# Router logits in the steady FFN loop: column-tiled strips with padded weights, an SBUF copy and a PE transpose, with new semaphores and a shared PSUM bank

A Trainium2 kernel in raw Bass, reviewed for correctness before it was run.

## The reference

~~~python
import numpy as np
import jax
import jax.numpy as jnp
def _softmax(x, axis=-1):
    return jax.nn.softmax(x, axis=axis)
def _gelu(x):
    return jax.nn.gelu(x, approximate=True)
def _silu(x):
    return jax.nn.silu(x)
def _sigmoid(x):
    return jax.nn.sigmoid(x)
def _layernorm(x, axis=-1, eps=1e-05):
    m = jnp.mean(x, axis=axis, keepdims=True)
    v = jnp.var(x, axis=axis, keepdims=True)
    return (x - m) / jnp.sqrt(v + eps)
def _scatter_add(tgt, idx, src, axis=0):
    return tgt.at[idx].add(src)
def _segment_sum(src, seg, n):
    return jax.ops.segment_sum(src, seg, n)
kernel_name = 'mk_macaron_d1_jaxref_r8_06feff'
def setup_inputs(seed: int=0):
    np.random.seed(seed)
    _w = jnp.asarray
    def _L0_attn_setup():
        import jax, jax.numpy as jnp
        import numpy as np
        B, S, D = (4, 256, 128)
        key = jax.random.key(seed)
        k1, k2, k3, k4 = jax.random.split(key, 4)
        x = jax.random.normal(k1, (B, S, D), dtype=jnp.float32)
        Qw = jax.random.normal(k2, (D, D), dtype=jnp.float32) / 40
        Kw = jax.random.normal(k3, (D, D), dtype=jnp.float32) / 40
        Vw = jax.random.normal(k4, (D, D), dtype=jnp.float32) / 40
        return {'x': x, 'Qw': Qw, 'Kw': Kw, 'Vw': Vw}
    _L0_attn_in = _L0_attn_setup()
    def _L0_ffn_setup():
        import jax, jax.numpy as jnp
        import numpy as np
        H = 128
        I = 64
        IS = 128
        E = 16
        G = 4
        TOPK_G = 2
        TOPK = 4
        SCALE = 2.5
        B, S = (2, 128)
        def _relu2(x):
            r = jax.nn.relu(x)
            return r * r
        def _route(scores, bias_corr):
            T = scores.shape[0]
            s_choice = scores + bias_corr
            gs = s_choice.reshape(T, G, E // G)
            group_scores = jnp.sum(jax.lax.top_k(gs, 2)[0], axis=-1)
            gidx = jax.lax.top_k(group_scores, TOPK_G)[1]
            gmask = jnp.sum(jax.nn.one_hot(gidx, G, dtype=scores.dtype), axis=1)
            smask = jnp.repeat(gmask, E // G, axis=1)
            masked = jnp.where(smask > 0, s_choice, 0.0)
            topk_idx = jax.lax.top_k(masked, TOPK)[1]
            topk_w = jnp.take_along_axis(scores, topk_idx, axis=1)
            topk_w = topk_w / (jnp.sum(topk_w, axis=-1, keepdims=True) + 1e-20)
            topk_w = topk_w * SCALE
            return (topk_idx, topk_w)
        key = jax.random.key(seed)
        ks = jax.random.split(key, 8)
        sd = 0.02
        return {'hidden_states': jax.random.normal(ks[0], (B, S, H), jnp.float32), 'Wg': jax.random.normal(ks[1], (E, H), jnp.float32) * sd, 'bias_corr': jax.random.normal(ks[2], (E,), jnp.float32) * 0.01, 'W1': jax.random.normal(ks[3], (E, I, H), jnp.float32) * sd, 'W2': jax.random.normal(ks[4], (E, H, I), jnp.float32) * sd, 'Ws1': jax.random.normal(ks[5], (IS, H), jnp.float32) * sd, 'Ws2': jax.random.normal(ks[6], (H, IS), jnp.float32) * sd}
    _L0_ffn_in = _L0_ffn_setup()
    _d = {'L0_attn_x': _L0_attn_in['x'], 'L0_attn_Qw': _L0_attn_in['Qw'], 'L0_attn_Kw': _L0_attn_in['Kw'], 'L0_attn_Vw': _L0_attn_in['Vw'], 'L0_ffn_Wg': _L0_ffn_in['Wg'], 'L0_ffn_bias_corr': _L0_ffn_in['bias_corr'], 'L0_ffn_W1': _L0_ffn_in['W1'], 'L0_ffn_W2': _L0_ffn_in['W2'], 'L0_ffn_Ws1': _L0_ffn_in['Ws1'], 'L0_ffn_Ws2': _L0_ffn_in['Ws2']}
    _x0 = _d['L0_attn_x']
    _d['L0_attn_x'] = jax.random.normal(jax.random.fold_in(jax.random.key(seed), 1), (8, 1024, 128), dtype=_x0.dtype)
    del _x0
    return _d
def reference(L0_attn_x, L0_attn_Qw, L0_attn_Kw, L0_attn_Vw, L0_ffn_Wg, L0_ffn_bias_corr, L0_ffn_W1, L0_ffn_W2, L0_ffn_Ws1, L0_ffn_Ws2):
    def _L0_attn_ref(x, Qw, Kw, Vw):
        import jax, jax.numpy as jnp
        import numpy as np
        B, S, D = (4, 256, 128)
        Q = x @ Qw
        K = x @ Kw
        V = x @ Vw
        d = x.shape[-1]
        S_len = x.shape[-2]
        mask = jnp.where(jnp.tril(jnp.ones((S_len, S_len), dtype=x.dtype)) == 0, -jnp.inf, 0.0).astype(x.dtype)
        scores = jnp.einsum('bqd,bkd->bqk', Q, K) / jnp.sqrt(jnp.asarray(d, x.dtype))
        scores = scores + mask
        attn = jax.nn.softmax(scores, axis=-1)
        return jnp.einsum('bqk,bkd->bqd', attn, V)
    def _L0_ffn_ref(hidden_states, Wg, bias_corr, W1, W2, Ws1, Ws2):
        import jax, jax.numpy as jnp
        import numpy as np
        H = 128
        I = 64
        IS = 128
        E = 16
        G = 4
        TOPK_G = 2
        TOPK = 4
        SCALE = 2.5
        B, S = (2, 128)
        def _relu2(x):
            r = jax.nn.relu(x)
            return r * r
        def _route(scores, bias_corr):
            T = scores.shape[0]
            s_choice = scores + bias_corr
            gs = s_choice.reshape(T, G, E // G)
            group_scores = jnp.sum(jax.lax.top_k(gs, 2)[0], axis=-1)
            gidx = jax.lax.top_k(group_scores, TOPK_G)[1]
            gmask = jnp.sum(jax.nn.one_hot(gidx, G, dtype=scores.dtype), axis=1)
            smask = jnp.repeat(gmask, E // G, axis=1)
            masked = jnp.where(smask > 0, s_choice, 0.0)
            topk_idx = jax.lax.top_k(masked, TOPK)[1]
            topk_w = jnp.take_along_axis(scores, topk_idx, axis=1)
            topk_w = topk_w / (jnp.sum(topk_w, axis=-1, keepdims=True) + 1e-20)
            topk_w = topk_w * SCALE
            return (topk_idx, topk_w)
        b, s, h = hidden_states.shape
        flat = hidden_states.reshape(-1, h)
        T = flat.shape[0]
        logits = flat.astype(jnp.float32) @ Wg.T
        scores = jax.nn.sigmoid(logits)
        topk_idx, topk_w = _route(scores, bias_corr)
        topk_w = topk_w.astype(hidden_states.dtype)
        cw = jnp.zeros((T, E), flat.dtype)
        cw = cw.at[jnp.arange(T)[:, None], topk_idx].add(topk_w)
        hid = _relu2(jnp.einsum('th,eih->eti', flat, W1))
        y = jnp.einsum('eti,ehi->eth', hid, W2)
        out = jnp.einsum('eth,te->th', y, cw)
        shared = _relu2(flat @ Ws1.T) @ Ws2.T
        return (out + shared).reshape(b, s, h)
    x = L0_attn_x
    x = x + 0.5 * _L0_ffn_ref(_layernorm(x, axis=-1), L0_ffn_Wg, L0_ffn_bias_corr, L0_ffn_W1, L0_ffn_W2, L0_ffn_Ws1, L0_ffn_Ws2)
    x = x + _L0_attn_ref(_layernorm(x, axis=-1), L0_attn_Qw, L0_attn_Kw, L0_attn_Vw)
    x = x + 0.5 * _L0_ffn_ref(_layernorm(x, axis=-1), L0_ffn_Wg, L0_ffn_bias_corr, L0_ffn_W1, L0_ffn_W2, L0_ffn_Ws1, L0_ffn_Ws2)
    return x
_drawn_inputs = setup_inputs
def setup_inputs(seed=0):
    import zlib
    import numpy as np
    out = dict(_drawn_inputs(seed))
    spreads = {}
    factors = {'L0_attn_Qw': 8.0,
     'L0_attn_Kw': 8.0,
     'L0_ffn_Wg': 5.266,
     'L0_ffn_bias_corr': 8.0,
     'L0_ffn_W1': 4.971,
     'L0_ffn_W2': 4.53,
     'L0_ffn_Ws1': 4.378,
     'L0_ffn_Ws2': 3.979}
    for name, (base, spread) in spreads.items():
        noise = np.random.default_rng([zlib.crc32(name.encode()), seed]).standard_normal(out[name].shape)
        drawn = base * np.exp(spread * noise) if base else spread * noise
        out[name] = jnp.asarray(drawn.astype(out[name].dtype))
    for name, factor in factors.items():
        out[name] = (out[name] * factor).astype(out[name].dtype)
    return out
~~~

## The kernel before

This version passed the check below.

Parts that the change does not touch are left out, as marked.

~~~python
import itertools
from contextlib import ExitStack
import concourse.bass as bass
from concourse import mybir
F32 = mybir.dt.float32
F32R = mybir.dt.float32r
BF16 = mybir.dt.bfloat16
I32 = mybir.dt.int32
ALU = mybir.AluOpType
ACT = mybir.ActivationFunctionType
AX = mybir.AxisListType
P = 128
LN_EPS = 1e-5
TOPK_G = 2
TOPK = 4
N_GRP = 4
ROUTE_SCALE = 2.5
ROUTE_EPS = 1e-20
ABSENT = -3.0e38
PICKED = 3.4028234663852886e38
RSQRT_GUESS = 0x5f3759df
MASKED = -1.0e30
class FfnSems:
    def __init__(self, sem, tag):
        self.stat = sem(tag + "stat")
        self.var_done = sem(tag + "var_done")
        self.rstd_done = sem(tag + "rstd_done")
        self.shift_done = sem(tag + "shift_done")
        self.xn_done = sem(tag + "xn_done")
        self.xn2_done = sem(tag + "xn2_done")
        self.xnT_done = sem(tag + "xnT_done")
        self.xf_done = sem(tag + "xf_done")
        self.xhi_done = sem(tag + "xhi_done")
        self.xlo_done = sem(tag + "xlo_done")
        self.lg_done = sem(tag + "lg_done")
        self.sig_done = sem(tag + "sig_done")
        self.denom_done = sem(tag + "denom_done")
        self.score_done = sem(tag + "score_done")
        self.route = sem(tag + "route")
        self.bias_done = sem(tag + "bias_done")
        self.wsum_done = sem(tag + "wsum_done")
        self.norm_done = sem(tag + "norm_done")
        self.scw_done = sem(tag + "scw_done")
        self.scwT_done = sem(tag + "scwT_done")
        self.wT_done = sem(tag + "wT_done")
        self.w_stored = sem(tag + "w_stored")
        self.w_loaded = [[sem(f"{tag}w_loaded{u}_{half}") for half in range(2)] for u in range(2)]
        self.up_done = sem(tag + "up_done")
        self.s_done = sem(tag + "s_done")
        self.sq_done = sem(tag + "sq_done")
# ... lines 51 to 77 left out
def macaron_kernel(nc, x, Qw, Kw, Vw, Wg, bias_corr, W1, W2, Ws1, Ws2, out):
    B, S, D = x.shape
    E, I, _ = W1.shape
    NT = B * S // P
    TG = 4
    GT = TG * P
    NG = NT // TG
    F = E * I + Ws1.shape[0]
    NCH = F // P
    NC = E * I // P
    QT = S // P
    EG = E // N_GRP
    UN = 2
    AHEAD = 4
    HB = 3
    RING = 6
    WHOLE = (5,)
    PREP = 4
    PR = 4
    PADT = 3 * TG
# ... lines 98 to 100 left out
    scratch = nc.dram_tensor("scratch", [2, NG, E, GT], F32, kind="Internal").ap()
    with ExitStack() as ctx:
        def sb(name, shape, dt=F32):
            return ctx.enter_context(nc.sbuf_tensor(name, shape, dt))
        def sem(name):
            return ctx.enter_context(nc.semaphore(name))
        x_sb = sb("x_sb", [P, NT + PADT, D])
        w_raw = sb("w_raw", [P, 2 * NCH * P])
        w1_raw = w_raw[:, 0:NCH * P].rearrange("p (c n) -> p c n", n=P)
        w2_raw = w_raw[:, NCH * P:].rearrange("p (c n) -> p c n", n=P)
        qk_raw = sb("qk_raw", [P, 2, D])
        wg_raw = sb("wg_raw", [E, D])
        w1_hi = sb("w1_hi", [P, NCH, P], F32R)
        w1_lo = sb("w1_lo", [P, NCH, P], F32R)
        w2_hi = sb("w2_hi", [P, NCH, D], F32R)
        w2_lo = sb("w2_lo", [P, NCH, D], F32R)
        w2_f = sb("w2_f", [P, len(WHOLE), D])
        wgT = sb("wgT", [P, E])
        qkT = sb("qkT", [P, 2, P])
        m_hi = sb("m_hi", [P, P], F32R)
        m_f = sb("m_f", [P, P])
        m_lo = sb("m_lo", [P, P], F32R)
        vw = sb("vw", [P, D])
        bias_bc = sb("bias_bc", [P, E])
        ident = sb("ident", [P, P])
        identb = sb("identb", [P, P], BF16)
        maskb = sb("maskb", [P, P], BF16)
        tick = sb("tick", [P, 3])
        neg_half = sb("neg_half", [P, QT])
        warm = sb("warm", [P, QT])
        bn = sb("bn", [P, QT, 6])
        powers = sb("powers", [P, 2 * TG])
        roots = sb("roots", [P, 2 * TG])
# ... lines 134 to 139 left out
        xn = sb("xn", [P, TG, D])
        x_f = sb("x_f", [P, UN, GT])
        x_hi = sb("x_hi", [P, UN, GT], F32R)
        x_lo = sb("x_lo", [P, UN, GT], F32R)
        scores = sb("scores", [P, UN, TG, E])
        inv_u = sb("inv_u", [P, TG, E])
        inv_w = sb("inv_w", [P, TG, E])
# ... lines 147 to 155 left out
        RT_COLS = 5 * TG * E + 2 * TG * N_GRP + E + 2 * TG + TG
# ... lines 157 to 170 left out
        q_hi = [x_hi[:].rearrange("p u n -> p (u n)"), shared_r[:, 0:S]]
        q_lo = [x_lo[:].rearrange("p u n -> p (u n)"), shared_r[:, S:2 * S]]
        nmax = sb("nmax", [P, UN, QT])
        rsum = sb("rsum", [P, UN, QT])
        rinv = sb("rinv", [P, 2, QT // 2])
        prob = shared[:].rearrange("p (r n) -> p r n", r=PR)
        HQ = QT // 2
        pT = [w_raw[:, 0:HQ * HQ * P].rearrange("p (k q) -> p k q", k=HQ),
              wb[:, 1].rearrange("p c n -> p (c n)")[:, 0:QT * HQ * P].rearrange("p (k q) -> p k q", k=QT)]
        uT = s_sb[:, AHEAD:AHEAD + 2, :]
        psum = ctx.enter_context(nc.psum_tensor("psum", [P, 8, 512], F32))
        up_ps = [psum[:, b, :] for b in range(HB)]
        o_ps = [psum[:, 3, :], psum[:, 4, :]]
        tr_ps = psum[:, 5, :]
        lg_ps = psum[:, 6, 0:P]
        wT_ps = psum[:, 6, P:2 * P]
        v_ps = psum[:, 7, :]
        sc_ps = [psum[:, 0:2, :].rearrange("p a n -> p (a n)"), psum[:, 2:4, :].rearrange("p a n -> p (a n)")]
        tp_ps = psum[:, 4:6, :].rearrange("p a n -> p (a n)")
        misc_ps = psum[:, 6, :]
        class RouteTiles:
            def __init__(self, home):
                ends = itertools.accumulate((TG * E,) * 5 + (TG * N_GRP,) * 2 + (E, 2 * TG, TG))
                cut = [home[:, a:b] for a, b in itertools.pairwise((0, *ends))]
                per_tile = lambda ap: ap.rearrange("p (t e) -> p t e", t=TG)
                self.inv, self.root, self.choice, self.masked = (per_tile(ap) for ap in cut[0:4])
                self.beats = cut[4].rearrange("p (t g j) -> p t g j", t=TG, g=N_GRP)
                self.top_sum = cut[5]
                self.gscore = per_tile(cut[6])
                self.bias = cut[7]
                self.mv = per_tile(cut[8])
                self.wsum = cut[9]
        on_sb, on_ps = RouteTiles(rt_sb[:]), RouteTiles(v_ps)
        q_ps, z_ps = psum[:, 1, :], psum[:, 3, :]
        u_ps = psum[:, 7, :]
        wt_ps = [psum[:, b, :] for b in (0, 1, 3, 4, 2)]
        N_SETS = len(wt_ps)
        x_in = [sem(f"x_in{g}") for g in range(4)]
        x_rest = sem("x_rest")
        wg_in, bias_in, w1_in, w2_in, small_in = sem("wg_in"), sem("bias_in"), sem("w1_in"), sem("w2_in"), sem("small_in")
        const_done, self_done = sem("const_done"), sem("const_self")
        wgT_done, wgT_copied = sem("wgT_done"), sem("wgT_copied")
        wt_done, wt_hi, wt_lo = sem("wt_done"), sem("wt_hi"), sem("wt_lo")
        m_done, m_copied, m_hi_done, m_ready = sem("m_done"), sem("m_copied"), sem("m_hi_done"), sem("m_ready")
        stored = sem("stored")
        FF = [FfnSems(sem, "f0_"), FfnSems(sem, "f1_")]
        AT = AttentionSems(sem)
# ... lines 218 to 224 left out
        def _(sp):
# ... lines 226 to 238 left out
            def ffn(phase):
                F = FF[phase]
                def spread(n, u):
                    sp.wait_ge(F.wT_done, n + 1)
                    row = scratch[phase, bass.ds(n, 1)].rearrange("n e (t p) -> (n e t) p", p=P)
                    sp.dma_start(row, wT[:]).then_inc(F.w_stored, 16)
# ... lines 245 to 252 left out
                    for half in range(2):
                        cs = slice(half * NC // 2, (half + 1) * NC // 2)
                        for e in range(P // I):
                            src = scratch[phase, bass.ds(n, 1)].rearrange("n (c e) t -> (n e) c t", e=P // I)[e:e + 1, cs, :]
                            sp.dma_start(wb[e * I:(e + 1) * I, u, cs], src.broadcast_to([I, NC // 2, GT])).then_inc(F.w_loaded[u][half], 16)
                def store(g):
                    sp.wait_ge(F.res_done, g + 1)
# ... lines 260 to 265 left out
                    for u in range(UN):
                        spread(i * UN + u, u)
                        if phase == 1:
                            store(i * UN + u - 3)
                if phase == 1:
                    for g in range(NG - 3, NG):
                        store(g)
            ffn(0)
            ffn(1)
            sp.wait_ge(stored, 16 * NG)
        @block.gpsimd
        def _(pool):
            nc.gpsimd.memset(ident[:], 0.0).then_inc(self_done, 1)
            nc.gpsimd.memset(maskb[:], 0.0).then_inc(self_done, 1)
            nc.gpsimd.memset(neg_half[:], -0.5).then_inc(const_done, 1)
            pool.wait_ge(self_done, 2)
            nc.gpsimd.affine_select(out=ident[:], in_=ident[:], compare_op=ALU.not_equal, fill=1.0, base=0,
                                    pattern=[[-1, P]], channel_multiplier=1).then_inc(const_done, 1)
            nc.gpsimd.affine_select(out=maskb[:], in_=maskb[:], compare_op=ALU.is_ge, fill=MASKED, base=0,
                                    pattern=[[-1, P]], channel_multiplier=1).then_inc(const_done, 1)
            nc.gpsimd.memset(x_sb[:, NT:NT + PADT, :], 0.0).then_inc(const_done, 1)
            def inv_std(S_, n, var, out_, readers):
                pool.wait_ge(S_.var_done, n + 1)
                for r, count in readers:
                    wait(pool, r, count)
                nc.gpsimd.tensor_tensor(out_, var, neg_half[:, 0:out_.shape[1]], ALU.pow).then_inc(S_.rstd_done, 1)
            def attention_inv(b):
                inv_std(AT, b, a_mv[:, :, 1], a_rstd[:], [(AT.zn_done, 2 * b)])
            def ffn(F):
                def norm_root(g):
                    pool.wait_ge(F.wsum_done, g + 1)
                    wait(pool, F.scw_done, g)
                    nc.gpsimd.tensor_tensor(wroot, wsum, neg_half[:, 0:TG], ALU.pow).then_inc(F.norm_done, 1)
                def lo_part(m, j):
                    if j % NCH in WHOLE:
                        return
                    pool.wait_ge(F.sq_done, m + 1)
                    nc.gpsimd.tensor_tensor(g_lo[:, j % RING, :], g_f[:, j % RING, :], g_hi[:, j % RING, :].bitcast(F32),
                                            ALU.subtract).then_inc(F.glo_done, 1)
                def x_lo_part(g, u):
                    pool.wait_ge(F.xhi_done, g + 1)
                    nc.gpsimd.tensor_tensor(x_lo[:, u, :], x_f[:, u, :], x_hi[:, u, :].bitcast(F32),
                                            ALU.subtract).then_inc(F.xlo_done, 1)
                def inv(n):
                    inv_std(F, n, var, rstd, [(F.xn_done, n), (F.xn2_done, n)])
                def inv_and_norm_root(g):
                    pool.wait_ge(F.var_done, g + PREP + 1)
                    pool.wait_ge(F.wsum_done, g + 3)
                    pool.wait_ge(F.xn_done, g + PREP)
                    pool.wait_ge(F.xn2_done, g + PREP)
                    pool.wait_ge(F.scw_done, g + 2)
                    nc.gpsimd.tensor_tensor(roots[:], powers[:], neg_half[:, 0:2 * TG], ALU.pow).then_inc(F.rstd_done, 1)
                def start():
                    inv(0)
# ... lines 320 to 357 left out
        def _(sc):
# ... lines 359 to 362 left out
            sc.wait_ge(const_done, 1)
            nc.scalar.activation(warm[:], neg_half[:], ACT.Sigmoid)
            def normalise(F, g, t):
                if t == 0:
# ... lines 367 to 371 left out
                    ins.then_inc(F.xn_done, 1)
                if t == TG - 1:
                    ins.then_inc(F.xn2_done, 1)
            def ffn(F, phase):
                def x_copy(g, u, src):
                    sc.wait_ge(F.xnT_done, g + 1)
                    wait(sc, F.xlo_done, g - 1)
                    wait(sc, F.lg_done, g - 1)
                    copy(x_f[:, u, :], src).then_inc(F.xf_done, 1)
                def x_hi_copy(g, u):
                    sc.wait_ge(F.xf_done, g + 1)
                    wait(sc, F.up_done, NCH * (g - 1))
                    if phase == 1 and isinstance(g, int) and g < UN:
                        sc.wait_ge(AT.sc_done, QT * (B - 1))
                    copy(x_hi[:, u, :], x_f[:, u, :]).then_inc(F.xhi_done, 1)
                def sigmoid(g, u, src, by_exp=False):
                    sc.wait_ge(F.lg_done, g + 1)
                    wait(sc, F.wsum_done, g - 1)
                    nc.scalar.activation(scores[:, u].rearrange("p t e -> p (t e)"), src[:, 0:TG * E],
                                         ACT.Exp if by_exp else ACT.Sigmoid, scale=-1.0 if by_exp else 1.0).then_inc(F.sig_done, 1)
                def wT_copy(g, src):
                    sc.wait_ge(F.scwT_done, g + 1)
                    wait(sc, F.w_stored, 16 * g)
                    copy(wT[:], src[0:E * TG, 0:P]).then_inc(F.wT_done, 1)
                def oT_copy(g, u):
                    sc.wait_ge(F.down_done, NCH * (g + 1))
                    wait(sc, F.oTr_done, g)
                    copy(oT[:], o_ps[u]).then_inc(F.oT_copied, 1)
                def square(m, j):
                    sc.wait_ge(F.s_done, m + 1)
                    wait(sc, F.down_done, m + 1 - RING)
                    if j % NCH not in WHOLE:
                        nc.scalar.activation(g_hi[:, j % RING, :], s_sb[:, j % RING, :], ACT.Square)
                    nc.scalar.activation(g_f[:, j % RING, :], s_sb[:, j % RING, :], ACT.Square).then_inc(F.sq_done, 1)
                def first_half(n):
                    for t in range(TG // 2):
                        normalise(F, n, t)
                def opening():
                    first_half(0)
                    sc.wait_ge(wgT_done, 1)
                    copy(wgT[:], lg_ps[:, 0:E]).then_inc(wgT_copied, 1)
                    x_copy(0, 0, tr_ps)
                    sigmoid(0, 0, lg_ps)
                    first_half(1)
                    x_hi_copy(0, 0)
                    weights_hi(0)
                    x_copy(1, 1, tr_ps)
                    weights_hi(1)
                    sigmoid(1, 1, lg_ps)
                    weights_hi(2)
                    weights_hi(3)
                    x_hi_copy(1, 1)
                    wT_copy(0, wT_ps)
                    first_half(2)
                    x_copy(2, 0, tr_ps)
                    sigmoid(2, 0, lg_ps)
                    weights_hi(4)
                    first_half(3)
# ... lines 430 to 435 left out
                def start(k):
                    for n in range(PREP):
                        if k == (1, 3, 9, 16)[n]:
                            first_half(n)
                        if k == (2, 4, 10, 17)[n]:
                            x_copy(n, n % UN, tr_ps)
                        if n < 3 and k == (3, 5, 11)[n]:
                            sigmoid(n, n % UN, tr_ps, by_exp=True)
                        if n < 2 and k == (8, 9)[n]:
                            x_hi_copy(n, n)
                        if n < 2 and k == (12, 16)[n]:
                            wT_copy(n, (tr_ps, u_ps)[n])
                def lead(c):
                    square(c, c)
                def body(i, first, last, extra):
                    for u in range(UN):
                        g = i * UN + u
                        for c in range(NCH):
                            j = u * NCH + c
                            if c == 0 and not (first and u == 0):
                                oT_copy(g - 1, 1 - u)
                            if c == 3 and not last:
                                sigmoid(g + 3, 1 - u, lg_ps)
                            if c in (4, 5) and not last:
                                for t in range((c - 4) * 2, (c - 4) * 2 + 2):
                                    normalise(F, g + PREP, t)
                            if c == 6 and not last:
                                x_hi_copy(g + 2, u)
                            if c == 7 and not last:
                                wT_copy(g + 2, wT_ps)
                            if c == 8 and not last:
                                x_copy(g + PREP, u, tr_ps)
                            if not (last and j + AHEAD >= UN * NCH):
                                square(i * (UN * NCH) + j + AHEAD, (j + AHEAD) % (UN * NCH))
                            extra(j)
                def run(first_extra, last_extra):
                    body(0, True, False, first_extra)
                    with sc.Fori(1, NG // UN - 1) as i:
                        body(i, False, False, nothing)
                    body(NG // UN - 1, False, True, last_extra)
                def close():
                    oT_copy(NG - 1, (NG - 1) % UN)
                return opening, start, lead, run, close
            def attention(close_ffn, start_ffn, lead_ffn):
                A = AT
                def z_hi_copy(b, u, half, src):
                    sc.wait_ge(A.t_done, 2 * b + half + 1)
                    copy(z_hi[:, u, half * 512:half * 512 + 512], src).then_inc(A.zhi_done, 1)
                def q_hi_copy(b, u, half, src):
                    sc.wait_ge(A.q_done, 2 * b + half + 1)
                    copy(q_hi[u][:, half * 512:half * 512 + 512], src).then_inc(A.qhi_done, 1)
                def uT_copy(b, half):
                    sc.wait_ge(A.u_done, 2 * b + half + 1)
                    wait(sc, A.out_done, 2 * (b - 1) + half + 1)
                    copy(uT[:, half, :], u_ps).then_inc(A.uT_done, 1)
                def exp(b, t, u):
                    m = QT * b + t
# ... lines 493 to 554 left out
            def weights_hi(w):
# ... lines 556 to 558 left out
                if w < 2:
                    copy(flat(w1_hi, w), src).then_inc(wt_hi, 1)
                elif w < 4:
                    for n, c in enumerate(WHOLE):
                        if c // 4 == w - 2:
                            copy(w2_f[:, n, :], src[:, (c % 4) * P:(c % 4 + 1) * P])
                    copy(flat(w2_hi, w - 2), src).then_inc(wt_hi, 1)
                else:
                    copy(w1_hi[:, NC, :], src[:, 0:P])
                    copy(w2_hi[:, NC, :], src[:, P:2 * P])
                    copy(qkT[:].rearrange("p c n -> p (c n)"), src[:, 2 * P:4 * P]).then_inc(wt_hi, 1)
            def attention_matrix():
                copy(identb[:], ident[:]).then_inc(m_copied, 1)
                sc.wait_ge(m_done, 1)
                copy(m_f[:], o_ps[1][:, 0:P], scale=float(D) ** -0.5).then_inc(m_copied, 1)
                sc.wait_ge(m_copied, 2)
                copy(m_hi[:], m_f[:]).then_inc(m_hi_done, 1)
            sc.wait_ge(const_done, 4)
            opening0, _, _, run0, close0 = ffn(FF[0], 0)
# ... lines 578 to 585 left out
        def _(v):
# ... lines 587 to 593 left out
            def weights_lo(w):
# ... lines 595 to 597 left out
                if w < 2:
                    tt(flat(w1_lo, w), src, f32(flat(w1_hi, w)), ALU.subtract).then_inc(wt_lo, 1)
                elif w < 4:
                    tt(flat(w2_lo, w - 2), src, f32(flat(w2_hi, w - 2)), ALU.subtract).then_inc(wt_lo, 1)
                else:
                    tt(w1_lo[:, NC, :], src[:, 0:P], f32(w1_hi[:, NC, :]), ALU.subtract)
                    tt(w2_lo[:, NC, :], src[:, P:2 * P], f32(w2_hi[:, NC, :]), ALU.subtract).then_inc(wt_lo, 1)
            def carry(place):
                nc.vector.memset(tick[:, place:place + 1], 0.0)
# ... lines 607 to 617 left out
            def ffn(F, phase):
                base = n_const if phase == 0 else 0
                STEPS = (2, 6, 5, 5, 4, 5, 3, 4, 1, 0)
                N_ROUTE = sum(STEPS)
# ... lines 622 to 644 left out
                def route(g, u, part):
                    done = [sum(STEPS[:part])]
                    score = scores[:, u]
                    T = home(g, PREP - 2)
# ... lines 649 to 661 left out
                    if part == 0:
                        v.wait_ge(F.sig_done, g + 1)
                        if phase == 1 and isinstance(g, int) and g < 3:
                            nc.vector.tensor_scalar(score, score, 1.0, None, ALU.add).then_inc(F.denom_done, 1)
# ... lines 666 to 671 left out
                        if phase == 1 and isinstance(g, int) and g == first_on_ps:
                            bias_copy(T)
                            v.wait_ge(F.bias_done, 2)
                        wait(v, F.wsum_done, g)
                        do(tt(T.choice, score, T.bias.unsqueeze(1).to_broadcast([P, TG, E]), ALU.add))
                        do(nc.vector.tensor_scalar(T.inv.bitcast(I32), score.bitcast(I32), -0.5, float(RSQRT_GUESS),
# ... lines 678 to 749 left out
                    if part == 8:
# ... lines 751 to 753 left out
                        nc.vector.tensor_scalar(wsum, T.wsum, ROUTE_EPS, 1.0 / ROUTE_SCALE,
                                                ALU.add, ALU.mult).then_inc(F.wsum_done, 1)
                    if part == 9:
                        if isinstance(g, int) and g < 2:
                            v.wait_ge(F.norm_done, g + 1)
                        else:
                            v.wait_ge(F.rstd_done, g + PREP - 1)
                        wait(v, F.scwT_done, g)
                        nc.vector.scalar_tensor_tensor(scw[:, 0:E, :].rearrange("p e t -> p t e"), T.root, -2.0, wroot.unsqueeze(2).to_broadcast([P, TG, E]),
# ... lines 763 to 869 left out
            def attention(close_ffn, start_ffn, lead_ffn):
                A = AT
                def z_lo_part(b, u, half, src):
                    v.wait_ge(A.zhi_done, 2 * b + half + 1)
                    cs = slice(half * 512, half * 512 + 512)
                    tt(z_lo[:, u, cs], src, f32(z_hi[:, u, cs]), ALU.subtract).then_inc(A.zlo_done, 1)
                def q_lo_part(b, u, half, src):
                    v.wait_ge(A.qhi_done, 2 * b + half + 1)
                    cs = slice(half * 512, half * 512 + 512)
                    tt(q_lo[u][:, cs], src, f32(q_hi[u][:, cs]), ALU.subtract).then_inc(A.qlo_done, 1)
                def row_max(b, t, u):
                    v.wait_ge(A.sc_done, QT * b + t + 1)
                    nc.vector.tensor_reduce(nmax[:, u, t:t + 1], sc_ps[t % 2][:, 0:(t + 1) * P], AX.X, ALU.max,
                                            negate=True).then_inc(A.max_done, 1)
                def stats(b, half):
                    norm_stats(A, a_bn, b * QT, range(half * HQ, (half + 1) * HQ))
# ... lines 886 to 980 left out
        def _(pe):
            mm = nc.tensor.matmul
            def split3(out_, l_hi, l_lo, r_hi, r_lo, start=True, stop=True):
                mm(out_, l_hi, r_hi, start=start, stop=False)
                mm(out_, l_hi, r_lo, start=False, stop=False)
                return mm(out_, l_lo, r_hi, start=False, stop=stop)
            def weights_transpose(w):
# ... lines 988 to 996 left out
                else:
                    pe.wait_ge(small_in, 16 * 3)
                    srcs = [w1_raw[:, NC, :], w2_raw[:, NC, :], qk_raw[:, 0, :], qk_raw[:, 1, :]]
                for c, src in enumerate(srcs):
                    ins = nc.tensor.transpose(dst[:, c * P:(c + 1) * P], src, ident[:])
                ins.then_inc(wt_done, 1)
            def attention_matrix():
                mm(o_ps[1][:, 0:P], qkT[:, 0, :], qkT[:, 1, :], start=True, stop=True).then_inc(m_done, 1)
            def ffn(F, phase):
                def xn_transpose(g, dst):
                    pe.wait_ge(F.xn_done, g + 1)
                    pe.wait_ge(F.xn2_done, g + 1)
                    for t in range(TG):
                        ins = nc.tensor.transpose(dst[:, t * P:(t + 1) * P], xn[:, t, :], ident[:])
                    ins.then_inc(F.xnT_done, 1)
                def logits(g, u, dst, wT_copied=0):
                    pe.wait_ge(F.xf_done, g + 1)
                    wait(pe, F.sig_done, g)
                    wait(pe, F.wT_done, wT_copied)
                    for t in range(TG):
                        ins = mm(dst[:, t * E:(t + 1) * E], x_f[:, u, t * P:(t + 1) * P], wgT[:], start=True, stop=True)
                    ins.then_inc(F.lg_done, 1)
                def w_transpose(g, dst, sigmoids=0):
                    pe.wait_ge(F.scw_done, g + 1)
                    wait(pe, F.sig_done, sigmoids)
                    wait(pe, F.wT_done, g)
                    nc.tensor.transpose(dst[:, 0:P], scw[:].rearrange("p e t -> p (e t)"), ident[:]).then_inc(F.scwT_done, 1)
                def up(g, c, m, j, u):
                    if c == 0:
                        pe.wait_ge(F.xlo_done, g + 1)
                    wait(pe, F.s_done, m + 1 - HB)
                    split3(up_ps[j % HB], w1_hi[:, c, :], w1_lo[:, c, :], x_hi[:, u, :], x_lo[:, u, :]).then_inc(F.up_done, 1)
                def down(g, c, m, j, u):
                    if c == 0:
                        wait(pe, F.oT_copied, g - 1)
                    if c in WHOLE:
                        pe.wait_ge(F.sq_done, m + 1)
                        mm(o_ps[u], w2_f[:, WHOLE.index(c), :], g_f[:, j % RING, :], start=(c == 0),
                           stop=(c == NCH - 1)).then_inc(F.down_done, 1)
                        return
                    pe.wait_ge(F.glo_done, g * (NCH - len(WHOLE)) + sum(k not in WHOLE for k in range(c + 1)))
                    split3(o_ps[u], w2_hi[:, c, :], w2_lo[:, c, :], g_hi[:, j % RING, :], g_lo[:, j % RING, :],
                           start=(c == 0), stop=(c == NCH - 1)).then_inc(F.down_done, 1)
                def o_transpose(g, copied):
                    pe.wait_ge(F.oT_copied, g + 1)
                    pe.wait_ge(F.xf_done, copied)
                    wait(pe, F.res_done, g)
                    for t in range(TG):
                        ins = nc.tensor.transpose(tr_ps[:, t * P:(t + 1) * P], oT[:, t * P:(t + 1) * P], ident[:])
                    ins.then_inc(F.oTr_done, 1)
                def opening():
                    pe.wait_ge(const_done, 2)
                    pe.wait_ge(wg_in, 16)
                    nc.tensor.transpose(lg_ps[:, 0:E], wg_raw[:], ident[0:E, 0:E]).then_inc(wgT_done, 1)
                    xn_transpose(0, tr_ps)
                    pe.wait_ge(wgT_copied, 1)
                    logits(0, 0, lg_ps)
                    weights_transpose(0)
                    weights_transpose(1)
                    pe.wait_ge(F.xf_done, 1)
                    xn_transpose(1, tr_ps)
                    logits(1, 1, lg_ps)
                    weights_transpose(2)
                    weights_transpose(3)
                    w_transpose(0, wT_ps, sigmoids=2)
                    pe.wait_ge(F.xf_done, 2)
                    xn_transpose(2, tr_ps)
                    logits(2, 0, lg_ps, wT_copied=1)
                    weights_transpose(4)
                    pe.wait_ge(F.xf_done, 3)
                    xn_transpose(3, tr_ps)
                    pe.wait_ge(wt_hi, N_SETS)
# ... lines 1069 to 1075 left out
                def start(k):
                    for n in range(PREP):
                        if k == (2, 4, 10, 17)[n]:
                            pe.wait_ge(*((AT.pT_done, QT * (B - 2)), (F.sig_done, 1), (AT.pT_done, QT * (B - 1)), (AT.pT_done, QT * B))[n])
                            xn_transpose(n, tr_ps)
                        if n < 3 and k == (3, 5, 11)[n]:
                            logits(n, n % UN, tr_ps)
                    if k == 12:
                        pe.wait_ge(F.sig_done, 3)
                        w_transpose(0, tr_ps)
                    if k == 16:
                        w_transpose(1, u_ps)
                def lead(c):
                    up(0, c, c, c, 0)
                def body(i, first, last, extra):
                    for u in range(UN):
                        g = i * UN + u
                        for c in range(NCH):
                            j = u * NCH + c
                            m = i * (UN * NCH) + j
                            if j + AHEAD < UN * NCH:
                                up(g + (c + AHEAD) // NCH, (c + AHEAD) % NCH, m + AHEAD, j + AHEAD, (j + AHEAD) // NCH)
                            elif not last:
                                up(g + 1, (c + AHEAD) % NCH, m + AHEAD, (j + AHEAD) % (UN * NCH), 0)
                            if c == 2 and not last:
                                logits(g + 3, 1 - u, lg_ps, wT_copied=g + 2)
                            if c == 2 and not (first and u == 0):
                                o_transpose(g - 1, NG + 2 if last else g + PREP)
                            if c == 6 and not last:
                                w_transpose(g + 2, wT_ps, sigmoids=g + 4)
                            if c == 7 and not last:
                                wait(pe, F.xf_done, g + PREP)
                                wait(pe, F.res_done, g)
                                xn_transpose(g + PREP, tr_ps)
                            down(g, c, m, j, u)
                            extra(j)
                def run(first_extra, last_extra):
                    if phase == 1:
                        pe.wait_ge(AT.pT_done, QT * B)
                    body(0, True, False, first_extra)
                    with pe.Fori(1, NG // UN - 1) as i:
                        body(i, False, False, nothing)
                    body(NG // UN - 1, False, True, last_extra)
                def close():
                    o_transpose(NG - 1, NG + 2)
                return opening, start, lead, run, close
            def attention(close_ffn, start_ffn, lead_ffn):
                A = AT
                N1 = FF[1]
                def z_transpose(b, u, half, dst):
                    pe.wait_ge(A.zn_done, 2 * b + half + 1)
                    for t in range(HQ):
                        ins = nc.tensor.transpose(dst[:, t * P:(t + 1) * P], zn[:, u, half * HQ + t, :], ident[:])
                    ins.then_inc(A.t_done, 1)
                def q_product(b, u, half, dst):
                    pe.wait_ge(A.zlo_done, 2 * b + half + 1)
                    cs = slice(half * 512, half * 512 + 512)
                    split3(dst, m_hi[:], m_lo[:], z_hi[:, u, cs], z_lo[:, u, cs]).then_inc(A.q_done, 1)
                def score(b, t, u):
                    if t % HQ == 0:
# ... lines 1136 to 1140 left out
                    for c0 in range(0, w, 512):
                        c1 = min(c0 + 512, w)
                        ins = split3(dst[:, c0:c1], q_hi[u][:, qs], q_lo[u][:, qs], z_hi[:, u, c0:c1], z_lo[:, u, c0:c1],
                                     stop=(c1 < w))
                    mm(dst[:, t * P:w], identb[:], maskb[:], start=False, stop=True).then_inc(A.sc_done, 1)
                def prob_transpose(b, t):
                    m = QT * b + t
                    pe.wait_ge(A.exp_done, m + 1)
                    wait(pe, A.pT_done, m)
                    if t == HQ and isinstance(b, int) and b >= B - 2:
                        pe.wait_ge(*((N1.sig_done, 2), (N1.wT_done, 1))[b - (B - 2)])
                    for k in range(t + 1):
                        ins = nc.tensor.transpose(tp_ps[:, k * P:(k + 1) * P], prob[:, t % PR, k * P:(k + 1) * P], ident[:])
# ... lines 1154 to 1219 left out
                def run():
# ... lines 1221 to 1232 left out
                    for c in range(1, AHEAD - 1):
                        lead_ffn(c)
                    pe.wait_ge(N1.wT_done, UN)
                    mix(b, u, 1, 0, QT)
                    start_ffn(17)
# ... lines 1238 to 1252 left out
_INS = ["L0_attn_x", "L0_attn_Qw", "L0_attn_Kw", "L0_attn_Vw", "L0_ffn_Wg", "L0_ffn_bias_corr", "L0_ffn_W1", "L0_ffn_W2",
        "L0_ffn_Ws1", "L0_ffn_Ws2"]
def kernel(**inputs):
# ... lines 1256 to 1261 left out
    for name in _INS:
        a = _np.ascontiguousarray(inputs[name])
        arrays[f"in_{name}"] = a
        args.append(nc.dram_tensor(f"in_{name}", a.shape, _mybir.dt.from_np(a.dtype), kind="ExternalInput").ap())
    shape = inputs["L0_attn_x"].shape
    args.append(nc.dram_tensor("out", shape, _mybir.dt.float32, kind="ExternalOutput").ap())
# ... lines 1268 to 1271 left out
~~~

## The change

In the steady FFN loop the router logits are now computed with the router weights stationary and the tokens moving. Four 32-row strips, one per token tile, fill the 128 partitions of one PSUM block. ScalarE copies the block to SBUF, a single PE transpose returns it to token-major layout, and the sigmoid reads the 16 real columns out of every 32. The weights are padded with zeros to 32 columns, and two new semaphores per phase carry the extra handoffs.

~~~diff
--- before.py
+++ after.py
@@ -31,8 +31,10 @@
         self.xnT_done = sem(tag + "xnT_done")
         self.xf_done = sem(tag + "xf_done")
         self.xhi_done = sem(tag + "xhi_done")
         self.xlo_done = sem(tag + "xlo_done")
+        self.lgT_done = sem(tag + "lgT_done")
+        self.lgT_copied = sem(tag + "lgT_copied")
         self.lg_done = sem(tag + "lg_done")
         self.sig_done = sem(tag + "sig_done")
         self.denom_done = sem(tag + "denom_done")
         self.score_done = sem(tag + "score_done")
@@ -114,9 +116,11 @@
         w1_lo = sb("w1_lo", [P, NCH, P], F32R)
         w2_hi = sb("w2_hi", [P, NCH, D], F32R)
         w2_lo = sb("w2_lo", [P, NCH, D], F32R)
         w2_f = sb("w2_f", [P, len(WHOLE), D])
-        wgT = sb("wgT", [P, E])
+        EP = P // TG
+        wgT = sb("wgT", [P, EP])
+        lgT = sb("lgT", [P, P])
         qkT = sb("qkT", [P, 2, P])
         m_hi = sb("m_hi", [P, P], F32R)
         m_f = sb("m_f", [P, P])
         m_lo = sb("m_lo", [P, P], F32R)
@@ -182,8 +186,9 @@
         up_ps = [psum[:, b, :] for b in range(HB)]
         o_ps = [psum[:, 3, :], psum[:, 4, :]]
         tr_ps = psum[:, 5, :]
         lg_ps = psum[:, 6, 0:P]
+        strips_ps = psum[:, 6, 2 * P:3 * P]
         wT_ps = psum[:, 6, P:2 * P]
         v_ps = psum[:, 7, :]
         sc_ps = [psum[:, 0:2, :].rearrange("p a n -> p (a n)"), psum[:, 2:4, :].rearrange("p a n -> p (a n)")]
         tp_ps = psum[:, 4:6, :].rearrange("p a n -> p (a n)")
@@ -277,8 +282,9 @@
         def _(pool):
             nc.gpsimd.memset(ident[:], 0.0).then_inc(self_done, 1)
             nc.gpsimd.memset(maskb[:], 0.0).then_inc(self_done, 1)
             nc.gpsimd.memset(neg_half[:], -0.5).then_inc(const_done, 1)
+            nc.gpsimd.memset(wgT[:, E:], 0.0).then_inc(wgT_copied, 1)
             pool.wait_ge(self_done, 2)
             nc.gpsimd.affine_select(out=ident[:], in_=ident[:], compare_op=ALU.not_equal, fill=1.0, base=0,
                                     pattern=[[-1, P]], channel_multiplier=1).then_inc(const_done, 1)
             nc.gpsimd.affine_select(out=maskb[:], in_=maskb[:], compare_op=ALU.is_ge, fill=MASKED, base=0,
@@ -383,8 +389,17 @@
                     wait(sc, F.up_done, NCH * (g - 1))
                     if phase == 1 and isinstance(g, int) and g < UN:
                         sc.wait_ge(AT.sc_done, QT * (B - 1))
                     copy(x_hi[:, u, :], x_f[:, u, :]).then_inc(F.xhi_done, 1)
+                def lgT_copy(g):
+                    sc.wait_ge(F.lgT_done, g - PREP + 2)
+                    wait(sc, F.lg_done, g)
+                    copy(lgT[:], strips_ps).then_inc(F.lgT_copied, 1)
+                def sigmoid_of_strips(g, u, src):
+                    sc.wait_ge(F.lg_done, g + 1)
+                    wait(sc, F.wsum_done, g - 1)
+                    nc.scalar.activation(scores[:, u], src.rearrange("p (t e) -> p t e", t=TG)[:, :, 0:E],
+                                         ACT.Sigmoid).then_inc(F.sig_done, 1)
                 def sigmoid(g, u, src, by_exp=False):
                     sc.wait_ge(F.lg_done, g + 1)
                     wait(sc, F.wsum_done, g - 1)
                     nc.scalar.activation(scores[:, u].rearrange("p t e -> p (t e)"), src[:, 0:TG * E],
@@ -408,9 +423,9 @@
                         normalise(F, n, t)
                 def opening():
                     first_half(0)
                     sc.wait_ge(wgT_done, 1)
-                    copy(wgT[:], lg_ps[:, 0:E]).then_inc(wgT_copied, 1)
+                    copy(wgT[:, 0:E], lg_ps[:, 0:E]).then_inc(wgT_copied, 1)
                     x_copy(0, 0, tr_ps)
                     sigmoid(0, 0, lg_ps)
                     first_half(1)
                     x_hi_copy(0, 0)
@@ -453,10 +468,12 @@
                         for c in range(NCH):
                             j = u * NCH + c
                             if c == 0 and not (first and u == 0):
                                 oT_copy(g - 1, 1 - u)
+                            if c == 2 and not last:
+                                lgT_copy(g + 3)
                             if c == 3 and not last:
-                                sigmoid(g + 3, 1 - u, lg_ps)
+                                sigmoid_of_strips(g + 3, 1 - u, lg_ps)
                             if c in (4, 5) and not last:
                                 for t in range((c - 4) * 2, (c - 4) * 2 + 2):
                                     normalise(F, g + PREP, t)
                             if c == 6 and not last:
@@ -1013,10 +1030,20 @@
                     pe.wait_ge(F.xf_done, g + 1)
                     wait(pe, F.sig_done, g)
                     wait(pe, F.wT_done, wT_copied)
                     for t in range(TG):
-                        ins = mm(dst[:, t * E:(t + 1) * E], x_f[:, u, t * P:(t + 1) * P], wgT[:], start=True, stop=True)
+                        ins = mm(dst[:, t * E:(t + 1) * E], x_f[:, u, t * P:(t + 1) * P], wgT[:, 0:E], start=True, stop=True)
                     ins.then_inc(F.lg_done, 1)
+                def logit_strips(g, u, wT_copied):
+                    pe.wait_ge(F.xf_done, g + 1)
+                    wait(pe, F.sig_done, g)
+                    wait(pe, F.wT_done, wT_copied)
+                    for t in range(TG):
+                        ins = mm(strips_ps[t * EP:(t + 1) * EP, :], wgT[:], x_f[:, u, t * P:(t + 1) * P], start=True, stop=True)
+                    ins.then_inc(F.lgT_done, 1)
+                def logits_transpose(g):
+                    pe.wait_ge(F.lgT_copied, g - PREP + 2)
+                    nc.tensor.transpose(lg_ps, lgT[:], ident[:]).then_inc(F.lg_done, 1)
                 def w_transpose(g, dst, sigmoids=0):
                     pe.wait_ge(F.scw_done, g + 1)
                     wait(pe, F.sig_done, sigmoids)
                     wait(pe, F.wT_done, g)
@@ -1048,9 +1075,9 @@
                     pe.wait_ge(const_done, 2)
                     pe.wait_ge(wg_in, 16)
                     nc.tensor.transpose(lg_ps[:, 0:E], wg_raw[:], ident[0:E, 0:E]).then_inc(wgT_done, 1)
                     xn_transpose(0, tr_ps)
-                    pe.wait_ge(wgT_copied, 1)
+                    pe.wait_ge(wgT_copied, 2)
                     logits(0, 0, lg_ps)
                     weights_transpose(0)
                     weights_transpose(1)
                     pe.wait_ge(F.xf_done, 1)
@@ -1096,10 +1123,12 @@
                             if j + AHEAD < UN * NCH:
                                 up(g + (c + AHEAD) // NCH, (c + AHEAD) % NCH, m + AHEAD, j + AHEAD, (j + AHEAD) // NCH)
                             elif not last:
                                 up(g + 1, (c + AHEAD) % NCH, m + AHEAD, (j + AHEAD) % (UN * NCH), 0)
-                            if c == 2 and not last:
-                                logits(g + 3, 1 - u, lg_ps, wT_copied=g + 2)
+                            if c == 1 and not last:
+                                logit_strips(g + 3, 1 - u, wT_copied=g + 2)
+                            if c == 3 and not last:
+                                logits_transpose(g + 3)
                             if c == 2 and not (first and u == 0):
                                 o_transpose(g - 1, NG + 2 if last else g + PREP)
                             if c == 6 and not last:
                                 w_transpose(g + 2, wT_ps, sigmoids=g + 4)
~~~

## The check

The check is the build for the chip, then a run in the instruction-level simulator with its race detector on. The run must end, and the outputs must be finite and agree with the reference within bounds. The ways it can end:

A. it passes
B. a data race: two accesses to the same memory (SBUF, PSUM or DRAM) that nothing orders, a PSUM bank conflict among them
C. a semaphore race: a wait that different increments can meet, or an increment or clear that is not ordered with a wait and can change what the wait sees
D. deadlock or hang: instructions wait on each other for ever, whether the build finds the cycle, the simulator stops, or the run times out
E. NaN or inf turns up in an output or on the way
F. wrong values: finite, but they differ from the reference by more than the check allows
G. a read of memory that was never written or still holds another tile's data, or an access out of bounds
H. the build refuses the kernel: no space, an operand or instruction that the hardware rules do not allow, or a check of the builder such as low-precision accumulation
I. the chip stops the program with an error

## The review, before the run

**Bank 6 inside the loop.** It now holds `lg_ps` (columns 0–127), `wT_ps` (128–255) and `strips_ps` (256–383), which do not overlap. PE and ScalarE must alternate on the whole bank.
- Strips for g+3 wait `sig_done >= g+3` and `wT_done >= g+2`, so sigmoid(g+2) and wT_copy(g+1) have finished reading.
- `lgT_copy` waits `lgT_done`, and the transpose waits `lgT_copied`.
- The sigmoid waits `lg_done >= g+4`, and `w_transpose` waits `sig_done >= g+4`.

Each handoff is covered. Every group here is one start/stop matmul, so clearing written-bits in the bank loses no partial sum.

**Counts.** With NG = 16, groups 0–13 run the new path, so there are 14 increments each of `lgT_done` and `lgT_copied`. With the argument g+3, `g - PREP + 2` equals g+1, which is the right value from group 0 onward. `lg_done` starts at 3 from the opening or `start`, and reaches g+4 after group g. `wait(sc, F.lg_done, g)` therefore means the previous transpose has finished reading `lgT`.

**x_f reuse.** `x_copy(g+4)` waits `lg_done >= g+3`. That increment now comes from the transpose, which follows the strips of g+2 on PE. Safe.

**Deadlock.**
- PE strips at c=1 need ScalarE work from group g-1.
- `lgT_copy` at ScalarE c=2 needs only PE c=1.
- The transpose at PE c=3 needs ScalarE c=2. It sits behind `up` of chunk 7, which needs chunk 4's `s_done`.
- The sigmoid at ScalarE c=3 needs that transpose.

The visible order shows no cycle.

**wgT.** Pool zeroes columns 16–31 and ScalarE writes 0–15. PE waits `wgT_copied >= 2`, and exactly two increments exist, so neither can stand in for the other. No wait for 1 remains in the visible code.

**Layout and initialisation.** `wgT.T @ x_f` gives [32, 128] at partitions 32t. The transpose puts tile t, expert e at column 32t+e, which matches the rearrange and `[:, :, 0:E]`. All 128 partitions of the strips are written, with the padded rows exactly 0, so `lgT` holds no garbage. The pad tiles of `x_sb` are zero.

**Numerics.** Operands stay fp32 and the same 128-term sums are formed. The extra fp32 transpose is of a kind the kernel already relies on. A top-k flip from rounding is possible but unlikely.

**Operand rules.** The strips start at PSUM partitions 0, 32, 64 and 96 with 32 columns each. The Trainium skill (TensorE: Matmul & The Clock Gate) allows those column tiles and takes the position from the output's start partition. No `tile_position` is given, so the builder must infer it, including for 96. No visible matmul in the old code did this. The operands are plain fp32, not float32r.

**Space.** SBUF grows by 512 + 64 bytes per partition. Buffers are heavily aliased and my estimate of the total is near the ceiling, so this is not fully closed. Four more semaphores look affordable.

**Least trusted place.** This is the phase-1 entry. Attention uses all of bank 6 as `misc_ps`, probably for the last output product, which VectorE would read. The first FFN write to that bank has moved from c=2 to c=1. At c=2 PE had passed `s_done >= 4`. At c=1 it has passed only `s_done >= 3`, along with `xf_done >= 4`, `sig_done >= 3`, `wT_done >= 2` and `pT_done`. If the last VectorE read was ordered only by chunk 3's `s_done`, the strips would race with it. An explicit wait in attention's tail would make the move harmless. The visible order, with the leads issued around `mix` and `start_ffn(17)`, suggests chunk 3 need not follow that read, so the old version probably had such a wait.

Chances: A 52, B 17, C 3, D 4, E 1, F 4, G 2, H 16, I 1.

Forecast: A.

## The result

The version failed with a data race.

~~~text
PsumBankConflict: PSUM bank conflict (core 0): DVE READ(psum) and the earlier PE WRITE(psum) both use PSUM bank 6, partitions 0-31, and nothing orders them: the earlier instruction is PE instruction #2052 and engine DVE is only synchronized with PE instructions through #2048. Two engines may not access one 2048-byte PSUM bank within the same 32-partition quadrant at the same time, reads included and whether or not their bytes overlap (here partitions 0-31 on PE and 0-127 on DVE): the bank is one single-ported RAM per partition and the hardware does not arbitrate. On trn2 the NEFF runs to completion and NRT reports TRAINIUM_NC_ERROR_TYPE_PSUM_COLLISION (NRT_EXEC_COMPLETED_WITH_ERR, code 1004), a colliding read can return corrupted data and a colliding Activation or DVE write is mostly dropped; measured for every pairing of a PE write, an Activation read or write and a DVE read or write in one block, clean across quadrants and across banks. Order the two with a semaphore wait, or put them on different banks. (neuron-cc's scheduler fences such pairs, in a pass concourse does not run; Tile serializes the accesses to each PSUM bank.)
Prior Instruction I-6945 :  PE Matmult wait:S[f1_wT_done]>=2 out=[dt.float32@psum_set+3328:[[4096, 32], [1, 128]]] in=[dt.float32@x_f_set+512:[[1024, 128], [1, 128]], dt.float32@wgT_set:[[32, 128], [1, 32]]] start_tensor_calc=True stop_tensor_calc=True tile_size=(128, 32) tile_position=(0, 0) 
Current Instruction I-4357 : DVE TensorScalarPtr wait:S[a_rinv_done]>=16 out=[dt.float32@x_sb_set+7680:[[9728, 128], [1, 128]]] in=[dt.float32@psum_set+3072:[[4096, 128], [1, 128]], dt.float32@rinv_set+4:[[8, 128], [1, 1]], dt.float32@x_sb_set+7680:[[9728, 128], [1, 128]]] op0=AluOpType.mult reverse0=False op1=AluOpType.add reverse1=False apply_transpose=False is_tensor_scalar_addr=False is_scalar_tensor_tensor=True is_tensor_tensor_scan=False negate_second_output=False 
~~~

## The repair

A later version passed the same check. Against the failing version:

~~~diff
--- before.py
+++ after.py
@@ -1118,19 +1118,19 @@
                     for u in range(UN):
                         g = i * UN + u
                         for c in range(NCH):
                             j = u * NCH + c
                             m = i * (UN * NCH) + j
                             if j + AHEAD < UN * NCH:
                                 up(g + (c + AHEAD) // NCH, (c + AHEAD) % NCH, m + AHEAD, j + AHEAD, (j + AHEAD) // NCH)
                             elif not last:
                                 up(g + 1, (c + AHEAD) % NCH, m + AHEAD, (j + AHEAD) % (UN * NCH), 0)
-                            if c == 1 and not last:
+                            if c == (2 if phase == 1 and first and u == 0 else 1) and not last:
                                 logit_strips(g + 3, 1 - u, wT_copied=g + 2)
                             if c == 3 and not last:
                                 logits_transpose(g + 3)
                             if c == 2 and not (first and u == 0):
                                 o_transpose(g - 1, NG + 2 if last else g + PREP)
                             if c == 6 and not last:
                                 w_transpose(g + 2, wT_ps, sigmoids=g + 4)
                             if c == 7 and not last:
                                 wait(pe, F.xf_done, g + PREP)
~~~

## Why

**The two accesses.** The offsets in the message identify both sides.

- The PE write goes to `psum_set+3328`. Since 3328 = 6 × 512 + 256, this is bank 6, column 256, where `strips_ps` begins. It reads `x_f_set+512`, the u = 1 half of `x_f`, and waits `f1_wT_done>=2`. In phase 1, the call `logit_strips(g + 3, 1 - u, wT_copied=g + 2)` with i = 0 and u = 0 has g = 0, which gives group 3, half 1 and `wT_copied` 2. `tile_position=(0, 0)` makes it the t = 0 strip.
- The DVE read starts at `psum_set+3072`, which is bank 6, column 0, in `misc_ps`. It adds into `x_sb_set+7680`. 7680 / 128 is tile 60, the fifth of the eight tiles of the last batch. It scales by `rinv_set+4`, the second half, and waits `a_rinv_done>=16`, which is 2 × B. This is attention's last residual work.

The read was meant to come first. In the simulated run the strip was already written when DVE read, and nothing ordered the two.

**What used to order them.** The waits of `logit_strips` for group 3 are `xf_done` ≥ 4, `sig_done` ≥ 3 and `wT_done` ≥ 2, all raised by ScalarE. `run` adds only `pe.wait_ge(AT.pT_done, QT * B)`. The old `logits` had the same waits, so its safety came from its place in the loop.

In `up`, PE waits `wait(pe, F.s_done, m + 1 - HB)` with HB = 3. In the first trip:

- at c = 1 it issues chunk 5, so PE has passed `s_done` ≥ 3;
- at c = 2 it issues chunk 6, so PE has passed `s_done` ≥ 4.

The old logits stood after the second. The change put phase 1's first FFN write to bank 6 after only the first. `for c in range(1, AHEAD - 1):` leads chunks 1 and 2 before `mix(b, u, 1, 0, QT)`, and chunk 3 is not among them. But DVE leads chunk 3 too in `for c in range(AHEAD):`, before the bank-6 read, so `s_done` ≥ 4 does not order the two; `pe.wait_ge(A.fin_done, 2 * B)` in `extra(1)`, behind c = 1 and ahead of c = 2, does.

**The overlap may go beyond the bank.** `misc_ps` is 512 columns wide, and the reported read takes 128 from column 0 for tile 60. If the other three tiles of that half follow in order, columns 256–383 hold tile 62's product, and the strips would overwrite it unread. The printed code does not show that layout.

**The repair.** The one changed line is `if c == (2 if phase == 1 and first and u == 0 else 1) and not last:`. For phase 1's first group (first trip, u = 0) it places the strips behind `up` of chunk 6 again, where the old logits stood. The strips can then start only after `s_done` ≥ 4. They also stand behind `extra(1)`, which waits `fin_done` ≥ 2 × B, raised by the last residual: that is a real order through a semaphore and an in-order engine, and the race is cured, not just hidden. All other groups keep c = 1. The transpose at c = 3 still follows the strips, and `lgT_copy` still waits `lgT_done`. The zero padding, the new semaphores, the column tiling and the strided sigmoid stay as they were, and the repaired version passes with them, so none of them is enough to cause the fault.

**Not settled.** DVE's code around the read is left out. Moving from c = 1 to c = 2 also puts `down` of chunk 1 and `extra(1)` ahead of the strips. The former's wait, `glo_done` ≥ 2, follows from chunk 1 and adds no visible order; the latter's body is not shown, and it carries the order. The gap between #2048 and #2052 is not tied to particular instructions here.

## On a chip

Yes, it can do harm when the two accesses overlap in time: the Trainium skill (PSUM — Partial Sum Buffer) says the hardware does not arbitrate two engines on one bank and quadrant, that the run ends with status 1004, and that a colliding read mostly returns wrong data, as the tool message also warns. If the strips land before DVE has read columns 256–383 and those hold an attention product, that product is lost even without a collision; this second harm rests on the inferred layout of `misc_ps`.

## The review in hindsight

The review named the right place and the right counts: phase-1 entry, c=2 moved to c=1, `s_done` 4 against 3, and a last VectorE read of `misc_ps`. It then chose another letter.

The step that went wrong is: "An explicit wait in attention's tail would make the move harmless." An explicit wait was assumed without being found, and its place was not checked: it stands in `extra(1)`, ahead of c = 2 but behind the strips at c = 1. Every printed PE wait on the path, in `logits`, `logit_strips`, `up`, `down` and `run`, could have been listed, and none up to c = 2 covers the last VectorE read of bank 6.

The lead range on PE did not settle the order. `range(1, AHEAD - 1)` is 1 and 2, and `body` starts with chunk 4. Chunk 3 is thus not led before `mix(b, u, 1, 0, QT)` in the printed lines, but VectorE leads it in `for c in range(AHEAD):`, before that read.

Since the old version passed, something had to order bank 6 at c = 2. The only visible wait at that point that PE lacked at c = 1 and that tells anything new about VectorE was chunk 3's `s_done`, and that comes before the read on VectorE, which leaves `extra(1)`. The suspicion was left open, not closed by a line, and it deserved far more than 17.

## What to carry to other kernels

When an instruction moves to an earlier place in a stream, list which semaphore waits it stood behind before and no longer stands behind, and ask what each of them ordered by transitivity. Do this above all for the first trip after a change of phase, where the previous phase may still be reading the same PSUM bank under another name. If no explicit wait on that last reader can be found in the code, suspect that the position, through the waits ahead of it, was the protection, and show or add a wait that orders the reader before moving it.
